# A change to a kernel

A Trainium2 kernel in raw Bass. Each change is traced through the code before it is run; then its result is given, and at the end why.

## The inputs

From the reference program:

~~~python
kernel_name = 'mk_decoder_preln_d2_seqx_r8_ae4f0e'
~~~

The reference program's inputs, by name, type and shape:

~~~text
x: float32 [8, 256, 128]
ctx_1024: float32 [8, 256, 128]
L0_attn_W_q: float32 [128, 128]
L0_attn_W_k: float32 [128, 128]
L0_attn_W_v: float32 [128, 128]
L0_attn_W_o: float32 [128, 128]
L0_xattn_Wq: float32 [128, 128]
L0_xattn_bq: float32 [128]
L0_xattn_Wk: float32 [32, 128]
L0_xattn_bk: float32 [32]
L0_xattn_Wv: float32 [32, 128]
L0_xattn_bv: float32 [32]
L0_xattn_Wo: float32 [128, 128]
L0_xattn_bo: float32 [128]
L0_ffn_W_in: float32 [2040, 128]
L0_ffn_b_in: float32 [2040]
L0_ffn_W_out: float32 [128, 2040]
L1_attn_Wq: float32 [128, 128]
L1_attn_bq: float32 [128]
L1_attn_Wk: float32 [128, 128]
L1_attn_bk: float32 [128]
L1_attn_Wv: float32 [128, 128]
L1_attn_bv: float32 [128]
L1_attn_Wo: float32 [128, 128]
L1_attn_bo: float32 [128]
L1_xattn_Wq: float32 [128, 128]
L1_xattn_bq: float32 [128]
L1_xattn_Wk: float32 [128, 128]
L1_xattn_bk: float32 [128]
L1_xattn_Wv: float32 [128, 128]
L1_xattn_bv: float32 [128]
L1_xattn_We: float32 [128, 256]
L1_xattn_be: float32 [128]
L1_ffn_mosa_router_w: float32 [128, 8]
L1_ffn_mosa_wqkv: float32 [128, 8, 192]
L1_ffn_mosa_wo: float32 [512, 128]
L1_ffn_dense_wqkv: float32 [128, 8, 192]
L1_ffn_dense_wo: float32 [512, 128]
~~~

## The kernel

This version passes the check below. Parts that the changes do not touch are left out, as marked.

~~~python
from contextlib import ExitStack
import numpy as np
import concourse.bass as bass
from concourse import mybir
ALU = mybir.AluOpType
ACT = mybir.ActivationFunctionType
AX_X = mybir.AxisListType.X
F32 = mybir.dt.float32
BF16 = mybir.dt.bfloat16
I32 = mybir.dt.int32
ds = bass.ds
P = 128
B = 8
T = 256
TILES = B * T // P
H = 16
DH = P // H
UNITS = B * H
BPAIRS = B // 2
TAIL = 4
SLOTS = 4
ROUNDS = UNITS // SLOTS
COLS = P // SLOTS
# ... lines 24 to 28 left out
class Sems:
# ... lines 30 to 35 left out
    def clear(self):
        numbers = sorted(s.num for s in self.made.values())
        first = 0
        for i in range(1, len(numbers) + 1):
            if i == len(numbers) or numbers[i] != numbers[i - 1] + 1:
                self.nc.gpsimd.sem_clear(range(numbers[first], numbers[i - 1] + 1))
                first = i
# ... lines 43 to 51 left out
    def step(ins):
        n[0] += 1
        ins.then_inc(chain, 1)
        v.wait_ge(chain, n[0])
# ... lines 56 to 69 left out
def before(i):
    return i + 1
def after(i):
    return i + 2
# ... lines 74 to 82 left out
def prepare_heads(nc, stage, X, ctx_dram, consts, tensors, drams, topk):
    ident = consts["ident"]
    qs, ks, vaug, w, bias, bo, parts = tensors
    w_dram, b_dram, bo_dram, rope_dram = drams
    with ExitStack() as ctx:
        def sb(name, shape, dt=F32):
            return ctx.enter_context(nc.sbuf_tensor(f"{stage}_{name}", shape, dt))
        def bank(name):
            return ctx.enter_context(nc.psum_tensor(f"{stage}_{name}", [P, 2, T], F32))
        sem = Sems(nc, ctx, stage + "p")
# ... lines 93 to 113 left out
        credited = xT_done + xnT_made + v_done + v_made + r_made + d1_made + xn_made + qk_done + part0_made + part1_made + part2_made
# ... lines 115 to 119 left out
        with nc.Block() as block:
# ... lines 121 to 152 left out
            def _(v):
# ... lines 154 to 166 left out
                def rotate_chunk(i, more):
                    if more:
                        normalise_chunk(i + 1)
                    for par in range(2):
# ... lines 171 to 176 left out
                        else:
                            for s in range(2):
                                v.scalar_tensor_tensor(r[:, par, s, :], A[:, s, :], bias[:, 2 * s:2 * s + 1], rope[:, s, :],
                                                       ALU.add, ALU.mult).then_inc(chain, 1)
                                v.scalar_tensor_tensor(r2[:, par, s, :], C[:, s, :], bias[:, 2 * s + 1:2 * s + 2],
                                                       rope[:, 2 + s, :], ALU.add, ALU.mult).then_inc(chain, 1)
                            v.wait_ge(chain, 4)
                            v.sem_clear(chain)
                            v.tensor_tensor(r[:, par], r[:, par], r2[:, par], ALU.add).then_inc(r_made[par], 1)
# ... lines 186 to 188 left out
            def _(act):
# ... lines 190 to 196 left out
                def copy_chunk(i, more):
                    for par in range(2):
                        act.wait_ge(v_done[par], after(i))
                        act.copy(by_batch(vaug)[:, :, ds(i, 1), :, par, 0:DH].rearrange("p k c h d -> p k (c h) d"),
                                 pV[par].rearrange("p k (h d) -> p k h d", d=DH)).then_inc(v_made[par], 1)
# ... lines 202 to 204 left out
                        act.copy(parts[:, ds(i, 1), 0, :, par], r[:, par].unsqueeze(1)).then_inc(part0_made[par], 1)
                    for par in range(2):
                        act.wait_ge(d1_made[par], after(i))
                        act.copy(parts[:, ds(i, 1), 1, :, par], d1[:, par].unsqueeze(1)).then_inc(part1_made[par], 1)
# ... lines 209 to 214 left out
            def _(pe):
# ... lines 216 to 222 left out
                def project_chunk(i, more):
                    for par in range(2):
# ... lines 225 to 227 left out
                        for s in range(2):
                            ins = pe.matmul(pA[par][:, s, :], w[:, 2 * s, :], src[s][:, par, :], start=True, stop=True)
                            if not topk:
# ... lines 231 to 242 left out
def attend_heads(nc, stage, X, consts, tensors, topk, attentions_before):
    ident, ones = consts["ident"], consts["ones"]
    qs, ks, vaug, w, bias, bo, parts = tensors
    with ExitStack() as ctx:
        def sb(name, shape, dt=F32):
            return ctx.enter_context(nc.sbuf_tensor(f"{stage}_{name}", shape, dt))
        def bank(name):
            return ctx.enter_context(nc.psum_tensor(f"{stage}_{name}", [P, 2, T], F32))
        sem = Sems(nc, ctx, stage + "a")
        m8 = sb("m8", [P, SLOTS, 2, 4, 8]) if topk else None
        nmax = sb("nmax", [P, SLOTS, 2])
# ... lines 254 to 303 stand in the diff
            def _(sp):
                for i in range(BPAIRS // 2, BPAIRS):
                    for part in range(3):
                        stack_part(sp, i, part, tensors, consts["stacked"][1])
                sp.wait_ge(consts["stacked"][1], half)
            @block.gpsimd
            def _(pool):
                for s in credited:
                    pool.sem_inc(s, 1)
                pool.memset(vslot[:], 0.0).then_inc(sem("vslot_cleared"), 1)
# ... lines 314 to 322 stand in the diff
                            pool.sem_inc(sem("waited_pool"), 1)
                            pool.tensor_scalar(nmax[:, j, :], m8[:, j, :, 0, 0], -1.0, 0.0, ALU.mult, ALU.add)\
# ... lines 325 to 334 stand in the diff
                    n = 0
                    for rnd in range(TOPK // 8):
                        src = pS[j] if rnd == 0 else rest[:, j]
                        for qt in range(2):
                            if rnd:
# ... lines 340 to 342 left out
                        for qt in range(2):
                            v.wait_ge(chain, n - 1)
                            ins = v.match_replace(rest[:, j, qt, :], m8[:, j, qt, rnd, :], src[:, qt, :], LOW)
                            if n < 4 * TOPK // 8 - 1:
                                ins.then_inc(chain, 1)
                            else:
                                ins.then_inc(topk_done[j], 1)
# ... lines 350 to 381 stand in the diff
                with v.Fori(0, B // TAIL) as i:
                    for j in range(TAIL):
                        units = oall[:, ds(i * (TAIL * H) + j // 2 * 2 * H + j % 2, H, step=2), :, :].rearrange("p h q d -> p q h d")
                        v.wait_ge(oT_done[j], before(i))
                        v.reciprocal(rsum[:, j], units[:, :, :, DH]).then_inc(tail, 1)
                        v.wait_ge(tail, 1)
                        v.sem_clear(tail)
                        v.tensor_tensor(on[:, j], units[:, :, :, 0:DH],
                                        rsum[:, j].unsqueeze(3).broadcast_to([P, 2, H, DH]), ALU.mult).then_inc(norm_done[j], 1)
                    for j in range(TAIL):
                        tiles = X[:, ds(i * (2 * TAIL) + j * 2, 2), :]
                        v.wait_ge(y_done[j], after(i))
# ... lines 394 to 437 stand in the diff
                        act.wait_ge(oT_done[j], after(i))
                        act.wait_ge(y_done[j], before(i))
# ... lines 440 to 493 stand in the diff
                        pe.wait_ge(norm_done[j], after(i))
                        pe.wait_ge(onT_made[j], before(i))
                        for qt in range(2):
                            ins = pe.transpose(pOT[j][:, qt * P:(qt + 1) * P],
                                               on[:, j, qt].rearrange("p h d -> p (h d)"), ident[:])
                        ins.then_inc(oT_done[j], 1)
                    for j in range(TAIL):
                        pe.wait_ge(onT_made[j], after(i))
                        pe.wait_ge(x_done[j], before(i))
                        for qt in range(2):
                            pe.matmul(pY[j][:, qt, :], onT[:, j, qt * P:(qt + 1) * P], w[:, 5, :], start=True, stop=False)
                            ins = pe.matmul(pY[j][:, qt, :], ones[0:1, :], bo[:], start=False, stop=True)
                        ins.then_inc(y_done[j], 1)
        sem.clear()
def head_attention(nc, stage, X, ctx_dram, consts, drams, topk, attentions_before):
    with ExitStack() as ctx:
        def sb(name, shape, dt=F32):
            return ctx.enter_context(nc.sbuf_tensor(f"{stage}_{name}", shape, dt))
        tensors = (
            consts["qs"],
            consts["ks"],
            sb("vaug", [P, 2, UNITS, DH + 1]),
# ... lines 516 to 518 left out
            sb("parts", [P, BPAIRS, 3, 2, 2, T], BF16),
        )
        prepare_heads(nc, stage, X, ctx_dram, consts, tensors, drams, topk)
        attend_heads(nc, stage, X, consts, tensors, topk, attentions_before)
DEPTH = 7
# ... lines 524 to 529 stand in the diff
          slice(level(7).start + 512, WIDTH)]
NCHUNK = -(-WIDTH // P)
def tree_ffn(nc, stage, X, consts, drams):
    ident = consts["ident"]
    win_dram, bin_dram, wout_dram = drams
    with ExitStack() as ctx:
        def sb(name, shape, dt=F32):
            return ctx.enter_context(nc.sbuf_tensor(f"{stage}_{name}", shape, dt))
        def bank(name):
            return ctx.enter_context(nc.psum_tensor(f"{stage}_{name}", [P, 512], F32))
        sem = Sems(nc, ctx, stage)
# ... lines 541 to 544 left out
        win = sb("win", [P, WIDTH])
        wout = sb("wout", [P, NCHUNK, P])
        b3 = consts["qs"][0:3].rearrange("p u n -> p (u n)")[:, 0:WIDTH]
        ones3 = sb("ones3", [3, P], BF16)
        xn = sb("xn", [P, 2, P])
        xnT = sb("xnT", [P, 2, P])
# ... lines 551 to 558 stand in the diff
        pY = bank("pY")
        def pair(name):
            return [sem(f"{name}{i}") for i in range(2)]
        xn_made, xT_done, xnT_made, y_done, x_done = (pair(n) for n in ("xn_made", "xT_done", "xnT_made", "y_done", "x_done"))
        logits, silu_made, decided, masked, aT_done, aT_made = (
            [pair(f"{n}{c}_") for c in range(4)] for n in ("logits", "silu", "decided", "masked", "aT_done", "aT_made"))
        credited = xn_made + xT_done + xnT_made + y_done + x_done + sum(
            logits + silu_made + decided[:2] + masked + aT_done + aT_made, [])
        def tiles(eng, step, finish):
            step(0, 0, None, 1)
            step(0, 1, 0, 0)
            with eng.Fori(1, TILES // 2) as i:
                step(i, 0, i - 1, 1)
                step(i, 1, i, 0)
            finish(TILES // 2 - 1, 1)
        def chunk_groups(g):
            return range(4 * g, 4 * g + 4)
        def rows(k):
            return min(P, WIDTH - k * P)
        with nc.Block() as block:
# ... lines 579 to 591 stand in the diff
                for s in credited:
                    pool.sem_inc(s, 1)
                pool.memset(ones3[:], 1.0).then_inc(sem("ones3_made"), 1)
# ... lines 595 to 607 stand in the diff
                chain = sem("path_chain")
                def start(i, par):
                    v.wait_ge(xT_done[par], before(i))
                    v.tensor_scalar(xn[:, par], X[:, ds(i * 2 + par, 1), :], mean[:, ds(i * 2 + par, 1)],
                                    rstd[:, ds(i * 2 + par, 1)], ALU.subtract, ALU.mult).then_inc(xn_made[par], 1)
                def end(i, par):
                    n = 0
                    for d in range(DEPTH):
# ... lines 616 to 627 left out
                        v.tensor_tensor(path[:, par, up.start:mid], path[:, par, lv], path[:, par, mid:up.stop],
                                        ALU.subtract).then_inc(chain, 1)
                        n += 1
                        if d >= DEPTH - 2:
                            v.wait_ge(chain, n)
                            v.sem_inc(decided[c][par], 1)
                    v.sem_clear(chain)
                    for c in range(4):
# ... lines 636 to 641 stand in the diff
                def step(i, par, before_i, before_par):
# ... lines 643 to 650 stand in the diff
                    act.wait_ge(xT_done[par], after(i))
                    act.wait_ge(logits[3][par], before(i))
                    act.copy(xnT[:, par], pX[:, 0:P]).then_inc(xnT_made[par], 1)
                    for c in range(4):
# ... lines 655 to 658 left out
                        act.activation(acts[:, par, CHUNKS[c]], pL[c][:, 0:size], ACT.Silu).then_inc(silu_made[c][par], 1)
                def end(i, par):
                    for g in range(4):
                        act.wait_ge(aT_done[g][par], after(i))
                        if g == 0:
                            act.wait_ge(y_done[par], before(i))
                        for k in chunk_groups(g)[-1:]:
                            n = rows(k)
                        if n == P:
                            ins = act.copy(actsT[:, par, 4 * g:4 * g + 4, :].rearrange("p k n -> p (k n)"), pT[g % 2][:])
                        else:
                            act.copy(actsT[:, par, 4 * g:4 * g + 3, :].rearrange("p k n -> p (k n)"), pT[g % 2][:, 0:3 * P])
                            ins = act.copy(actsT[0:n, par, 4 * g + 3, :], pT[g % 2][0:n, 3 * P:4 * P])
                        ins.then_inc(aT_made[g][par], 1)
                def step(i, par, before_i, before_par):
                    start(i, par)
                    if before_i is not None:
                        end(before_i, before_par)
                tiles(act, step, end)
            @block.tensor
            def _(pe):
                pe.wait_ge(sem("w_in"), 48)
                pe.wait_ge(sem("b3_in"), 48)
                pe.wait_ge(sem("ones3_made"), 1)
                def start(i, par, before_i, before_par):
# ... lines 684 to 686 left out
                    pe.transpose(pX[:, 0:P], xn[:, par], ident[:]).then_inc(xT_done[par], 1)
                    pe.wait_ge(xnT_made[par], after(i))
                    for c in range(4):
# ... lines 690 to 693 left out
                        pe.matmul(pL[c][:, 0:size], ones3[:], b3[:, CHUNKS[c]], start=False, stop=True).then_inc(logits[c][par], 1)
                def end(i, par):
# ... lines 696 to 705 left out
                    pe.wait_ge(x_done[1 - par], after(i - 1) if par == 0 else after(i))
# ... lines 707 to 711 left out
                    ins.then_inc(y_done[par], 1)
                def step(i, par, before_i, before_par):
                    start(i, par, before_i, before_par)
                    if before_i is not None:
                        end(before_i, before_par)
                tiles(pe, step, end)
        sem.clear()
def entangled_attention(nc, stage, X, ctx_dram, consts, drams):
    ident, ones = consts["ident"], consts["ones"]
    w_dram, b_dram, bvrow_dram = drams
    with ExitStack() as ctx:
        def sb(name, shape, dt=F32):
            return ctx.enter_context(nc.sbuf_tensor(f"{stage}_{name}", shape, dt))
        def bank(name):
            return ctx.enter_context(nc.psum_tensor(f"{stage}_{name}", [P, 2, T], F32))
        sem = Sems(nc, ctx, stage)
# ... lines 728 to 740 left out
        vaug = sb("vaug", [P, 2, 2, P + 1])
        entT = sb("entT", [P, 2, T])
        nmax = sb("nmax", [P, 2, 2])
        prob = sb("prob", [P, 2, 2, T])
        probT = sb("probT", [P, 2, 2, T])
        rsum = sb("rsum", [P, 2, 2])
        pX, pQK, pVT, pV, pE, pS, pPT, pO = (bank(n) for n in ("pX", "pQK", "pVT", "pV", "pE", "pS", "pPT", "pO"))
# ... lines 748 to 764 left out
        with nc.Block() as block:
# ... lines 766 to 777 left out
            def _(v):
# ... lines 779 to 795 left out
                def end(i, par):
# ... lines 797 to 813 left out
            def _(act):
# ... lines 815 to 825 left out
                def end(i, par):
                    act.wait_ge(nmax_made[par], after(i))
                    act.wait_ge(t_done[par], before(i))
                    for qt in range(2):
                        ins = act.activation(prob[:, par, qt, :], pS[:, qt, :], ACT.Exp, bias=nmax[:, par, qt:qt + 1])
                    ins.then_inc(exp_done[par], 1)
# ... lines 832 to 835 left out
            def _(pe):
# ... lines 837 to 860 left out
                def end(i, par):
# ... lines 862 to 885 left out
HW = 64
K = T // 8
MASKED = -1e30
def route_tokens(nc, stage, X, consts, shared, drams):
    ident = consts["ident"]
    xn_all, xnT_all, slots = shared
    with ExitStack() as ctx:
        def sb(name, shape, dt=F32):
            return ctx.enter_context(nc.sbuf_tensor(f"{stage}r_{name}", shape, dt))
        def bank(name):
            return ctx.enter_context(nc.psum_tensor(f"{stage}r_{name}", [P, 2, T], F32))
        sem = Sems(nc, ctx, stage + "r")
        ROWS = NH * B
# ... lines 899 to 905 left out
        scores = sb("scores", [ROWS, T])
# ... lines 907 to 948 left out
                def step(ins):
                    n[0] += 1
                    ins.then_inc(chain, 1)
                    v.wait_ge(chain, n[0])
# ... lines 953 to 1000 left out
def dense_heads(nc, stage, X, consts, shared, drams):
    ident = consts["ident"]
    xn_all, xnT_all, slots = shared
    HP = NH // 2
    with ExitStack() as ctx:
        def sb(name, shape, dt=F32):
            return ctx.enter_context(nc.sbuf_tensor(f"{stage}d_{name}", shape, dt))
        def bank(name, shape=(P, 2, T)):
            return ctx.enter_context(nc.psum_tensor(f"{stage}d_{name}", list(shape), F32))
        sem = Sems(nc, ctx, stage + "d")
# ... lines 1011 to 1013 left out
        identb = sb("identb", [P, P], BF16)
        causal = sb("causal", [P, P], BF16)
# ... lines 1016 to 1018 left out
        vaug = sb("vaug", [P, 2, 2, 2, HW + 1])
        nmax = sb("nmax", [P, 2, 2, 2])
        prob = sb("prob", [P, 2, 2, 2, T])
        probT = sb("probT", [P, 2, 3, P])
        rsum = sb("rsum", [P, 2, 2, 2])
        on = sb("on", [P, 2, HP, 2, HW])
        onT = sb("onT", [P, 2, HP, P])
        pA, pC, pV, pPT, pO, pM = (bank(n) for n in ("pA", "pC", "pV", "pPT", "pO", "pM"))
        pS = bank("pS", (P, 2, 2, T))
# ... lines 1028 to 1034 left out
        t_done, probT_made = (t0_done, t1_done), (probT0_made, probT1_made)
        batch_names = ("xb_made", "oT0_done", "oT1_done", "onT0_made", "onT1_made", "y_done", "x_done")
        bmade = {n: sem(n) for n in batch_names}
        xb_made, oT0_done, oT1_done, onT0_made, onT1_made, y_done, x_done = (bmade[n] for n in batch_names)
        BLOCKS = ((0, 0), (0, 1), (1, 1))
        def near(b, hp):
            b, hp = b + hp // HP, hp % HP
            return b, hp, b * 2 + hp // 2, hp % 2
# ... lines 1043 to 1055 left out
        with nc.Block() as block:
# ... lines 1057 to 1083 left out
            def _(v):
# ... lines 1085 to 1091 left out
                def maxima(b, hp, i, par):
                    v.wait_ge(s_done[par], after(i))
                    v.wait_ge(exp_done[par], before(i))
                    v.tensor_reduce(nmax[:, par, 0, :], pS[:, :, 0, 0:P], AX_X, ALU.max, negate=True)
                    v.tensor_reduce(nmax[:, par, 1, :], pS[:, :, 1, :], AX_X, ALU.max, negate=True).then_inc(nmax_made[par], 1)
                def evacuate(b, hp, i, par):
                    _, _, li, lp = near(b, hp - 1)
                    v.wait_ge(t_done[1][par], after(i))
                    v.wait_ge(o_done[lp], after(li))
                    v.tensor_copy(probT[:, 1], flatPT).then_inc(probT_made[1][par], 1)
# ... lines 1102 to 1113 left out
                def add(b):
                    v.wait_ge(y_done, after(b))
                    v.tensor_tensor(X[:, ds(b * 2, 2), :], X[:, ds(b * 2, 2), :], pM[:, :, 0:P], ALU.add).then_inc(x_done, 1)
                def step(b, hp, first, last):
                    if follows(b) and hp == 2:
                        lift(b - 1)
                    maxima(*near(b, hp))
                    if not last:
                        tables(*near(b, hp + 1))
                    if not first:
                        evacuate(*near(b, hp - 1))
                        normalise(*near(b, hp - 1))
                    if follows(b) and hp == 3:
                        add(b - 1)
                def finish(b):
                    evacuate(*near(b, -1))
                    normalise(*near(b, -1))
                    lift(b - 1)
                    add(b - 1)
# ... lines 1133 to 1135 left out
            def _(act):
                def place_v(b, hp, i, par):
                    act.wait_ge(v_done[par], after(i))
                    act.wait_ge(o_done[par], before(i))
                    act.copy(vaug[:, par, :, :, 0:HW], pV[:, :, 0:P].rearrange("p k (x d) -> p k x d", x=2)).then_inc(v_made[par], 1)
                def exponentials(b, hp, i, par):
                    act.wait_ge(nmax_made[par], after(i))
                    act.wait_ge(t_done[1][par], before(i))
                    for x in range(2):
                        for qt in range(2):
                            n = (qt + 1) * P
                            ins = act.activation(prob[:, par, x, qt, 0:n], pS[:, x, qt, 0:n], ACT.Exp, bias=nmax[:, par, qt, x:x + 1])
                    ins.then_inc(exp_done[par], 1)
                def evacuate(b, hp, i, par):
                    _, _, li, lp = near(b, hp - 1)
                    act.wait_ge(t_done[0][par], after(i))
                    act.wait_ge(o_done[lp], after(li))
                    act.copy(probT[:, 0], flatPT).then_inc(probT_made[0][par], 1)
                def lift(b):
                    act.wait_ge(oT0_done, after(b))
                    act.wait_ge(y_done, before(b))
                    act.copy(onT[:, 0], pM[:].rearrange("p a (k q) -> p (a k) q", k=2)).then_inc(onT0_made, 1)
                def step(b, hp, first, last):
                    if follows(b) and hp == 1:
                        lift(b - 1)
                    exponentials(*near(b, hp))
                    if not first:
                        evacuate(*near(b, hp - 1))
                    if not last:
                        place_v(*near(b, hp + 1))
                def finish(b):
                    evacuate(*near(b, -1))
                    lift(b - 1)
                place_v(*near(0, 0))
                units(act, step, finish)
            @block.tensor
            def _(pe):
                pe.wait_ge(sem("w_in"), 48)
                pe.wait_ge(sem("mask_made"), 4)
                def project_qk(b, hp, i, par):
                    _, _, li, lp = near(b, hp - 1)
                    pe.wait_ge(r2_made[lp], after(li))
                    for s in range(2):
                        pe.matmul(pA[:, s, :], w[:, 2 * s, hp, :], xnT_all[:, ds(b * T, T)], start=True, stop=True)
                        ins = pe.matmul(pC[:, s, :], w[:, 2 * s + 1, hp, :], xnT_all[:, ds(b * T, T)], start=True, stop=True)
                    ins.then_inc(qk_done[par], 1)
                def project_v(b, hp, i, par):
                    _, _, li, lp = near(b, hp - 1)
                    if hp == 0:
                        pe.wait_ge(xb_made, after(b))
                    pe.wait_ge(v_made[lp], after(li))
                    for kt in range(2):
                        ins = pe.matmul(pV[:, kt, 0:P], xb[:, kt * P:(kt + 1) * P], w[:, 4, hp, :], start=True, stop=True)
                    ins.then_inc(v_done[par], 1)
                def scores(b, hp, i, par):
# ... lines 1191 to 1205 stand in the diff
                        _, _, li, lp = near(b, hp - 1)
                        pe.wait_ge(exp_done[par], after(i))
                        pe.wait_ge(probT_made[1][lp], after(li))
                    else:
                        pe.wait_ge(probT_made[0][par], after(i))
                    for j, (kt, qt) in enumerate(BLOCKS):
                        ins = pe.transpose(flatPT[:, j, :], prob[:, par, x, qt, kt * P:(kt + 1) * P], ident[:])
                    ins.then_inc(t_done[x][par], 1)
                def products(b, hp, i, par):
                    _, _, li, lp = near(b, hp - 1)
                    pe.wait_ge(v_made[par], after(i))
                    pe.wait_ge(on_made[lp], after(li))
                    for x in range(2):
                        pe.wait_ge(probT_made[x][par], after(i))
                        pe.matmul(o[:, 0, x, :], probT[:, x, 0, :], vaug[:, par, 0, x, :], start=True, stop=True)
                        pe.matmul(o[:, 1, x, :], probT[:, x, 1, :], vaug[:, par, 0, x, :], start=True, stop=False)
                        ins = pe.matmul(o[:, 1, x, :], probT[:, x, 2, :], vaug[:, par, 1, x, :], start=False, stop=True)
                    ins.then_inc(o_done[par], 1)
                def turn(b, qt):
                    if qt == 0:
                        pe.wait_ge(on_made[1], b * 2 + 3)
                        pe.wait_ge(x_done, before(b))
# ... lines 1228 to 1233 left out
                def project_out(b):
# ... lines 1235 to 1238 left out
                    ins.then_inc(y_done, 1)
# ... lines 1240 to 1256 left out
                def finish(b):
                    transposes(*near(b, -1), 0)
                    transposes(*near(b, -1), 1)
                    products(*near(b, -1))
                    turn(b - 1, 0)
                    turn(b - 1, 1)
                    project_out(b - 1)
# ... lines 1264 to 1267 left out
def sparse_heads(nc, stage, X, consts, shared, drams):
    ident = consts["ident"]
    xn_all, xnT_all, slots = shared
    with ExitStack() as ctx:
        def sb(name, shape, dt=F32):
            return ctx.enter_context(nc.sbuf_tensor(f"{stage}m_{name}", shape, dt))
        def bank(name):
            return ctx.enter_context(nc.psum_tensor(f"{stage}m_{name}", [P, 2, T], F32))
        sem = Sems(nc, ctx, stage + "m")
# ... lines 1277 to 1280 left out
        identb = sb("identb", [P, P], BF16)
# ... lines 1282 to 1289 left out
        vaug = sb("vaug", [P, 2, HW + 1])
        nmax = sb("nmax", [P, 2])
        prob = sb("prob", [P, 2, P])
        probT = sb("probT", [P, 2, P])
# ... lines 1294 to 1298 left out
        pG, pQ, pQs, pV, pS, pT, pO, pY = (bank(n) for n in ("pG", "pQ", "pQs", "pV", "pS", "pT", "pO", "pY"))
# ... lines 1300 to 1308 left out
        with nc.Block() as block:
# ... lines 1310 to 1368 left out
                    v.tensor_reduce(nmax[:], pS[:, :, 0:P], AX_X, ALU.max, negate=True).then_inc(made["nmax_made"], 1)
# ... lines 1370 to 1372 left out
                    v.tensor_copy(probT[:], pT[:, :, 0:P]).then_inc(made["probT_made"], 1)
# ... lines 1374 to 1385 left out
                    v.tensor_tensor(X[:, ds(b * 2, 2), :], X[:, ds(b * 2, 2), :], pY[:, :, 0:P], ALU.add).then_inc(made["x_done"], 1)
# ... lines 1387 to 1422 left out
            def _(pe):
# ... lines 1424 to 1455 left out
                def project_v(b):
                    pe.wait_ge(made["v_made"], before(b))
                    for n in range(NH):
                        rows = slice(n % 4 * K, n % 4 * K + K)
                        ins = pe.matmul(pV[rows, n // 4, 0:HW], xgT[:, n * K:(n + 1) * K], w[:, n, 4, :], start=True, stop=True,
                                        skip_group_check=True)
                    ins.then_inc(made["v_done"], 1)
                def step(b, more):
# ... lines 1464 to 1494 left out
                    for n in range(NH):
                        rows = slice(n % 4 * K, n % 4 * K + K)
                        ins = pe.matmul(pG[rows, n // 4, 0:P], avT[:, n // 4, rows], wo[:, n, :], start=True, stop=True,
                                        skip_group_check=True)
# ... lines 1499 to 1524 left out
def build(nc, ins, out, stages=(1, 2, 3, 4, 5, 6)):
    with ExitStack() as ctx:
        def sb(name, shape, dt=F32):
            return ctx.enter_context(nc.sbuf_tensor(name, shape, dt))
        X = sb("X", [P, TILES, P])
        ident = sb("ident", [P, P])
        ones = sb("ones", [P, P])
        stack_ctx = ExitStack()
        qs = stack_ctx.enter_context(nc.sbuf_tensor("qs", [P, UNITS, T], BF16))
        ks = stack_ctx.enter_context(nc.sbuf_tensor("ks", [P, UNITS, T], BF16))
# ... lines 1535 to 1592 left out
def lay_out(x):
# ... lines 1594 to 1605 left out
    def rows(q, k, v, swap):
# ... lines 1607 to 1651 left out
    ins = {k: nc.dram_tensor(f"in_{k}", v.shape, mybir.dt.from_np(v.dtype), kind="ExternalInput").ap()
           for k, v in arrays.items()}
# ... lines 1654 to 1657 left out
~~~

## The check

Each version is built for the chip and then run in the instruction-level simulator with its race detector on. The run must end, and the outputs must be finite and agree with the reference within bounds. A version can fail by a data race, a semaphore race, a deadlock, NaN or inf, wrong values, a read of memory that it has not written, or a refusal by the build. The simulator fills memory that was never written with NaN and refuses most reads of bytes that still belong to an earlier tile.

## Change 1, to the kernel above

~~~diff
--- before.py
+++ after.py
@@ -254,50 +254,55 @@
         prob = sb("prob", [P, SLOTS, 2, T])
         rest = sb("rest", [P, SLOTS, 2, T]) if topk else None
         prest = sb("prest", [P, 2, 2, T]) if topk else None
-        probT = sb("probT", [P, SLOTS, 2, T])
+        SETS = 1 if topk else 2
+        probT = [sb(f"probT{c}", [P, SLOTS, 2, T]) for c in range(SETS)]
         vslot = sb("vslot", [P, 2, SLOTS, COLS])
         oT = sb("oT", [P, T])
         oall = parts[:, 0:BPAIRS // 2].rearrange("p c t s a n -> p (c t s a n)").bitcast(F32)[:, 0:UNITS * 2 * (DH + 1)]\
             .rearrange("p (u q d) -> p u q d", q=2, d=DH + 1)
         rsum = sb("rsum", [P, TAIL, 2, H])
         on = prob[:, 0:TAIL, :, 0:P].rearrange("p j q (h d) -> p j q h d", d=DH)
-        onT = probT[:, 0:TAIL, 0, :]
+        onT = probT[0][:, 0:TAIL, 0, :]
         pS = [bank(f"pS{i}") for i in range(SLOTS)]
-        pPT = [bank(f"pPT{i}") for i in range(2)]
-        bankO, bankQ = bank("pO"), bank("pQ")
+        banksPT = [bank(f"pPT{i}") for i in range(3)]
+        pPT, last_use = [banksPT[i] for i in (0, 1, 2, 1)], (4, 2, 4, 2)
+        bankO = bank("pO")
         pO = bankO[:, 0, :]
-        pQ = bankQ[:, :, 0:P]
+        pQ = bankO[:, 1, :].rearrange("p (q c) -> p q c", q=2)
         pOT = [t[:, 0, :] for t in pS]
-        pY = [t[:, :, 0:P] for t in pPT + [bankO, bankQ]]
-        s_done, nmax_made, exp_done, p_made, t_done, probT_made, pv_done, topk_done = (
+        pY = [t[:, :, 0:P] for t in banksPT + [bankO]]
+        s_done, nmax_made, exp_done, p_made, t_done, probT_made, topk_done = (
             [sem(f"{n}{j}") for j in range(SLOTS)]
-            for n in ("s_done", "nmax_made", "exp_done", "p_made", "t_done", "probT_made", "pv_done", "topk_done"))
-        v_placed = [sem(f"v_placed{j}") for j in range(SLOTS)]
-        o_lifted, o_turned, o_kept = sem("o_lifted"), sem("o_turned"), sem("o_kept")
+            for n in ("s_done", "nmax_made", "exp_done", "p_made", "t_done", "probT_made", "topk_done"))
+        v_placed, pv_done, o_lifted, o_turned, o_kept = sem("v_placed"), sem("pv_done"), sem("o_lifted"), sem("o_turned"), sem("o_kept")
         norm_done, oT_done, onT_made, y_done, x_done = (
             [sem(f"{n}{j}") for j in range(TAIL)] for n in ("norm_done", "oT_done", "onT_made", "y_done", "x_done"))
-        credited = (s_done + nmax_made + exp_done + p_made + t_done + probT_made + pv_done + topk_done + v_placed
-                    + [o_lifted, o_turned, o_kept] + norm_done + oT_done + onT_made + y_done + x_done)
+        credited = (s_done + nmax_made + exp_done + p_made + t_done + probT_made + topk_done
+                    + [v_placed, pv_done, o_lifted, o_turned, o_kept] + norm_done + oT_done + onT_made + y_done + x_done)
         dve_evacuates = () if topk else (0, 2)
-        def near(i, j):
-            return i + j // SLOTS, j % SLOTS
+        def near(i, j, c):
+            return i + j // SLOTS, j % SLOTS, (c + j // SLOTS) % SETS
+        def set_free(i):
+            return before(i) if SETS == 1 else i
         def keep(i, copy):
             copy(oall[:, ds(i * SLOTS, SLOTS), :, :].rearrange("p a q d -> p q a d"),
                  pQ.rearrange("p q (a d) -> p q a d", a=SLOTS)[:, :, :, 0:DH + 1]).then_inc(o_kept, 1)
         def rounds(eng, step, finish, pause=None):
             for j in range(SLOTS):
-                step(0, j, True, False)
+                step(0, j, 0, True, False)
+            def middle(k):
+                for c in (1, 0):
+                    for j in range(SLOTS):
+                        step(k * 2 + (1 if c else 2), j, c % SETS, False, False)
             if pause:
-                with eng.Fori(1, ROUNDS // 2 - 1) as i:
-                    for j in range(SLOTS):
-                        step(i, j, False, False)
+                with eng.Fori(0, ROUNDS // 4 - 1) as k:
+                    middle(k)
                 pause()
-            with eng.Fori(ROUNDS // 2 - 1 if pause else 1, ROUNDS - 1) as i:
-                for j in range(SLOTS):
-                    step(i, j, False, False)
+            with eng.Fori(ROUNDS // 4 - 1 if pause else 0, ROUNDS // 2 - 1) as k:
+                middle(k)
             for j in range(SLOTS):
-                step(ROUNDS - 1, j, False, True)
-            finish(ROUNDS - 1)
+                step(ROUNDS - 1, j, 1 % SETS, False, True)
+            finish(ROUNDS - 1, 1 % SETS)
         half = 16 * 2 * len(TERMS) * BPAIRS // 2 * (attentions_before + 1)
         with nc.Block() as block:
             @block.sync
@@ -314,9 +319,6 @@
                 pool.wait_ge(sem("vslot_cleared"), 1)
                 with pool.Fori(0, ROUNDS) as i:
                     for j in range(SLOTS):
-                        pool.wait_ge(pv_done[j], before(i))
-                        pool.tensor_copy(vslot[:, :, j, 0:DH + 1].unsqueeze(2), vaug[:, :, ds(i * SLOTS + j, 1), :])\
-                            .then_inc(v_placed[j], 1)
                         if topk:
                             pool.wait_ge(topk_done[j], after(i))
                             pool.wait_ge(exp_done[j], before(i))
@@ -325,10 +327,14 @@
                                 .then_inc(nmax_made[j], 1)
                             pool.wait_ge(exp_done[j], after(i))
                             pool.tensor_tensor(prob[:, j], prob[:, j], prest[:, j % 2], ALU.subtract).then_inc(p_made[j], 1)
+                        if j == 1:
+                            pool.wait_ge(pv_done, before(i))
+                            ins = pool.tensor_copy(vslot[:, :, :, 0:DH + 1], vaug[:, :, ds(i * SLOTS, SLOTS), :])
+                            ins.then_inc(v_placed, 1)
             @block.vector
             def _(v):
                 chain = sem("topk_chain")
-                def largest(i, j):
+                def largest(i, j, c):
                     v.wait_ge(s_done[j], after(i))
                     v.wait_ge(exp_done[j], before(i))
                     v.sem_inc(sem("waited_dve"), 1)
@@ -350,32 +356,32 @@
                             n += 1
                     v.wait_ge(chain, 4 * TOPK // 8 - 1)
                     v.sem_clear(chain)
-                def maxima(i, j):
+                def maxima(i, j, c):
                     v.wait_ge(s_done[j], after(i))
                     v.wait_ge(exp_done[j], before(i))
                     v.tensor_reduce(nmax[:, j, :], pS[j][:], AX_X, ALU.max, negate=True).then_inc(nmax_made[j], 1)
-                def evacuate(i, j):
+                def evacuate(i, j, c):
                     if j in dve_evacuates:
                         v.wait_ge(t_done[j], after(i))
-                        v.wait_ge(pv_done[j], before(i))
-                        v.tensor_copy(probT[:, j], pPT[j % 2][:]).then_inc(probT_made[j], 1)
+                        v.wait_ge(pv_done, set_free(i))
+                        v.tensor_copy(probT[c][:, j], pPT[j][:]).then_inc(probT_made[j], 1)
                 search = largest if topk else maxima
-                def step(i, j, first, last):
+                def step(i, j, c, first, last):
                     if not last or j + 2 < SLOTS:
-                        search(*near(i, j + 2))
+                        search(*near(i, j + 2, c))
                     if not first or j > 0:
-                        evacuate(*near(i, j - 1))
+                        evacuate(*near(i, j - 1, c))
                     if not first and j == 3:
                         keep_round(i - 1)
                 def keep_round(i):
                     if not topk:
                         v.wait_ge(o_turned, after(i))
                         keep(i, v.tensor_copy)
-                def finish(i):
-                    evacuate(i, SLOTS - 1)
+                def finish(i, c):
+                    evacuate(i, SLOTS - 1, c)
                     keep_round(i)
-                search(0, 0)
-                search(0, 1)
+                search(0, 0, 0)
+                search(0, 1, 0)
                 rounds(v, step, finish)
                 v.wait_ge(o_kept, after(ROUNDS - 1))
                 tail = sem("tail_chain")
@@ -394,44 +400,44 @@
                         v.tensor_tensor(tiles, tiles, pY[j], ALU.add).then_inc(x_done[j], 1)
             @block.scalar
             def _(act):
-                def exponentials(i, j):
+                def exponentials(i, j, c):
                     act.wait_ge(nmax_made[j], after(i))
                     act.wait_ge(t_done[j], before(i))
                     if topk:
-                        li, lj = near(i, j - 2)
+                        li, lj, _ = near(i, j - 2, c)
                         act.wait_ge(p_made[lj], after(li))
                         for qt in range(2):
                             act.activation(prest[:, j % 2, qt, :], rest[:, j, qt, :], ACT.Exp, bias=nmax[:, j, qt:qt + 1])
                     for qt in range(2):
                         ins = act.activation(prob[:, j, qt, :], pS[j][:, qt, :], ACT.Exp, bias=nmax[:, j, qt:qt + 1])
                     ins.then_inc(exp_done[j], 1)
-                def evacuate(i, j):
+                def evacuate(i, j, c):
                     if j not in dve_evacuates:
                         act.wait_ge(t_done[j], after(i))
-                        act.wait_ge(pv_done[j], before(i))
-                        act.copy(probT[:, j], pPT[j % 2][:]).then_inc(probT_made[j], 1)
+                        act.wait_ge(pv_done, set_free(i))
+                        act.copy(probT[c][:, j], pPT[j][:]).then_inc(probT_made[j], 1)
                 def lift(i):
-                    act.wait_ge(pv_done[SLOTS - 1], after(i))
+                    act.wait_ge(pv_done, after(i))
                     act.wait_ge(o_turned, before(i))
                     act.copy(oT[:], pO).then_inc(o_lifted, 1)
                 def keep_round(i):
                     if topk:
                         act.wait_ge(o_turned, after(i))
                         keep(i, act.copy)
-                def step(i, j, first, last):
+                def step(i, j, c, first, last):
+                    if not last or j + 1 < SLOTS:
+                        exponentials(*near(i, j + 1, c))
                     if not first and j == 2:
                         lift(i - 1)
-                    if not last or j + 1 < SLOTS:
-                        exponentials(*near(i, j + 1))
                     if not first or j > 0:
-                        evacuate(*near(i, j - 1))
+                        evacuate(*near(i, j - 1, c))
                     if not first and j == 3:
                         keep_round(i - 1)
-                def finish(i):
-                    evacuate(i, SLOTS - 1)
+                def finish(i, c):
+                    evacuate(i, SLOTS - 1, c)
                     lift(i)
                     keep_round(i)
-                exponentials(0, 0)
+                exponentials(0, 0, 0)
                 rounds(act, step, finish)
                 with act.Fori(0, B // TAIL) as i:
                     for j in range(TAIL):
@@ -440,54 +446,53 @@
                         act.activation(onT[:, j], pOT[j], ACT.Identity, bias=bias[:, 4:5]).then_inc(onT_made[j], 1)
             @block.tensor
             def _(pe):
-                def scores(i, j):
+                def scores(i, j, c):
                     pe.wait_ge(exp_done[j], before(i))
                     unit = ds(i * SLOTS + j, 1)
                     for qt in range(2):
                         ins = pe.matmul(pS[j][:, qt, :], qs[0:KROWS, unit, qt * P:(qt + 1) * P],
                                         ks[0:KROWS, unit, :], start=True, stop=True)
                     ins.then_inc(s_done[j], 1)
-                def transposes(i, j):
+                def transposes(i, j, c):
                     pe.wait_ge((p_made if topk else exp_done)[j], after(i))
-                    li, lj = near(i, j - 2)
+                    li, lj, _ = near(i, j - last_use[j], c)
                     pe.wait_ge(probT_made[lj], after(li))
                     for kt in range(2):
                         for qt in range(2):
-                            ins = pe.transpose(pPT[j % 2][:, kt, qt * P:(qt + 1) * P], prob[:, j, qt, kt * P:(kt + 1) * P], ident[:])
+                            ins = pe.transpose(pPT[j][:, kt, qt * P:(qt + 1) * P], prob[:, j, qt, kt * P:(kt + 1) * P], ident[:])
                     ins.then_inc(t_done[j], 1)
-                def products(i, j):
-                    pe.wait_ge(probT_made[j], after(i))
-                    pe.wait_ge(v_placed[j], after(i))
-                    if j == 0:
-                        pe.wait_ge(o_lifted, before(i))
+                def products(i, c):
+                    pe.wait_ge(o_kept, before(i))
+                    pe.wait_ge(v_placed, after(i))
+                    for j in range(SLOTS):
+                        pe.wait_ge(probT_made[j], after(i))
                     for kt in range(2):
-                        ins = pe.matmul(pO[j * COLS:(j + 1) * COLS, :], vslot[:, kt, j, :], probT[:, j, kt, :],
-                                        start=(kt == 0), stop=(kt == 1), skip_group_check=True)
-                    ins.then_inc(pv_done[j], 1)
+                        for j in range(SLOTS):
+                            ins = pe.matmul(pO[j * COLS:(j + 1) * COLS, :], vslot[:, kt, j, :], probT[c][:, j, kt, :],
+                                            start=(kt == 0), stop=(kt == 1), skip_group_check=True)
+                    ins.then_inc(pv_done, 1)
                 def turn(i):
                     pe.wait_ge(o_lifted, after(i))
-                    pe.wait_ge(o_kept, before(i))
                     for qt in range(2):
                         ins = pe.transpose(pQ[:, qt, :], oT[:, qt * P:(qt + 1) * P], ident[:])
                     ins.then_inc(o_turned, 1)
-                def step(i, j, first, last):
+                def step(i, j, c, first, last):
                     if not last or j + 3 < SLOTS:
-                        scores(*near(i, j + 3))
+                        scores(*near(i, j + 3, c))
                     if not first and j == 3:
                         turn(i - 1)
-                    transposes(i, j)
-                    if not first or j >= 2:
-                        products(*near(i, j - 2))
-                def finish(i):
-                    products(i, SLOTS - 2)
-                    products(i, SLOTS - 1)
+                    transposes(i, j, c)
+                    if not first and j == 0:
+                        products(i - 1, (c + 1) % SETS)
+                def finish(i, c):
+                    products(i, c)
                     turn(i)
                 def second_half():
                     pe.wait_ge(consts["stacked"][1], half)
                 pe.wait_ge(consts["zeroed"], consts["zeroed_by"])
                 pe.wait_ge(consts["stacked"][0], half)
                 for j in range(3):
-                    scores(0, j)
+                    scores(0, j, 0)
                 rounds(pe, step, finish, second_half)
                 with pe.Fori(0, B // TAIL) as i:
                     for j in range(TAIL):
@@ -524,6 +529,7 @@
 TREES = 8
 NODES = 2 ** (DEPTH + 1) - 1
 WIDTH = TREES * NODES
+BROWS = 120
 def level(d):
     return slice(TREES * (2 ** d - 1), TREES * (2 ** (d + 1) - 1))
 CHUNKS = [slice(0, level(5).stop), level(6), slice(level(7).start, level(7).start + 512),
@@ -551,8 +557,8 @@
         acts = sb("acts", [P, 2, WIDTH])
         path = sb("path", [P, 2, WIDTH], BF16)
         actsT = sb("actsT", [P, 2, NCHUNK, P])
-        brow = actsT[0:1, 0].rearrange("p k n -> p (k n)")[:, 0:WIDTH]
-        bparts = acts[0:1].rearrange("p a n -> p (a n)").bitcast(BF16)[:, 0:3 * WIDTH].rearrange("p (c n) -> p c n", c=3)
+        bspread = sb("bspread", [BROWS, WIDTH // BROWS])
+        bparts = sb("bparts", [BROWS, 3, WIDTH // BROWS], BF16)
         pL = [bank(f"pL{c}") for c in range(4)]
         pX = bank("pX")
         pT = [bank(f"pT{c}") for c in range(2)]
@@ -579,13 +585,13 @@
             @block.sync
             def _(sp):
                 sp.dma_start(win[:], win_dram).then_inc(sem("w_in"), 16)
-                sp.dma_start(brow, bin_dram).then_inc(sem("b_in"), 16)
+                sp.dma_start(bspread[:], bin_dram.rearrange("a (p n) -> (a p) n", p=BROWS)).then_inc(sem("b_in"), 16)
                 full = (NCHUNK - 1) * P
                 sp.dma_start(wout[:, 0:NCHUNK - 1, :], wout_dram[0:full, :].rearrange("(k p) n -> p k n", p=P)).then_inc(sem("w_in"), 16)
                 sp.dma_start(wout[0:WIDTH - full, NCHUNK - 1, :], wout_dram[full:WIDTH, :]).then_inc(sem("w_in"), 16)
                 sp.wait_ge(sem("b_split"), 4)
                 for i in range(3):
-                    sp.dma_start(b3[i:i + 1, :], bparts[0:1, i, :]).then_inc(sem("b3_in"), 16)
+                    sp.dma_start(b3[i:i + 1, :].rearrange("a (p n) -> a p n", p=BROWS), bparts[:, i, :]).then_inc(sem("b3_in"), 16)
                 sp.wait_ge(sem("b3_in"), 48)
             @block.gpsimd
             def _(pool):
@@ -595,13 +601,13 @@
                 pool.memset(path[:, :, level(0)], 1.0).then_inc(sem("root_made"), 1)
                 split = sem("b_split")
                 pool.wait_ge(sem("b_in"), 16)
-                pool.tensor_copy(bparts[0:1, 0, :], brow).then_inc(split, 1)
+                pool.tensor_copy(bparts[:, 0, :], bspread[:]).then_inc(split, 1)
                 pool.wait_ge(split, 1)
-                pool.tensor_tensor(brow, brow, bparts[0:1, 0, :], ALU.subtract).then_inc(split, 1)
+                pool.tensor_tensor(bspread[:], bspread[:], bparts[:, 0, :], ALU.subtract).then_inc(split, 1)
                 pool.wait_ge(split, 2)
-                pool.tensor_copy(bparts[0:1, 1, :], brow).then_inc(split, 1)
+                pool.tensor_copy(bparts[:, 1, :], bspread[:]).then_inc(split, 1)
                 pool.wait_ge(split, 3)
-                pool.tensor_tensor(bparts[0:1, 2, :], brow, bparts[0:1, 1, :], ALU.subtract).then_inc(split, 1)
+                pool.tensor_tensor(bparts[:, 2, :], bspread[:], bparts[:, 1, :], ALU.subtract).then_inc(split, 1)
             @block.vector
             def _(v):
                 layernorm_stats(v, sem, X, stats, mean, rstd, lntmp)
@@ -636,6 +642,7 @@
                         v.wait_ge(silu_made[c][par], after(i))
                         v.tensor_tensor(acts[:, par, CHUNKS[c]], acts[:, par, CHUNKS[c]], path[:, par, CHUNKS[c]],
                                         ALU.mult).then_inc(masked[c][par], 1)
+                def add(i, par):
                     v.wait_ge(y_done[par], after(i))
                     v.tensor_tensor(X[:, ds(i * 2 + par, 1), :], X[:, ds(i * 2 + par, 1), :], pY[:, 0:P].unsqueeze(1),
                                     ALU.add).then_inc(x_done[par], 1)
@@ -643,8 +650,14 @@
                     start(i, par)
                     if before_i is not None:
                         end(before_i, before_par)
+                    if not (isinstance(i, int) and i == 0):
+                        add(i - 1, par)
+                def finish(i, par):
+                    end(i, par)
+                    add(i, 0)
+                    add(i, 1)
                 v.wait_ge(sem("root_made"), 1)
-                tiles(v, step, end)
+                tiles(v, step, finish)
             @block.scalar
             def _(act):
                 def start(i, par):
@@ -1191,15 +1204,14 @@
                     _, _, li, lp = near(b, hp - 1)
                     pe.wait_ge(r_made[par], after(i))
                     pe.wait_ge(exp_done[lp], after(li))
-                    for x in range(2):
-                        rows = slice(x * HW, (x + 1) * HW)
-                        for qt in range(2):
-                            n = (qt + 1) * P
-                            q = r[rows, par, 0, qt * P:(qt + 1) * P]
-                            if qt:
-                                pe.matmul(pS[:, x, qt, 0:P], q, r[rows, par, 1, 0:P], start=True, stop=True)
-                            pe.matmul(pS[:, x, qt, n - P:n], q, r[rows, par, 1, n - P:n], start=True, stop=False)
-                            ins = pe.matmul(pS[:, x, qt, n - P:n], identb[:], causal[:], start=False, stop=True)
+                    for qt in range(2):
+                        for kt in range(qt + 1):
+                            for x in range(2):
+                                rows = slice(x * HW, (x + 1) * HW)
+                                pe.matmul(pS[:, x, qt, kt * P:(kt + 1) * P], r[rows, par, 0, qt * P:(qt + 1) * P],
+                                          r[rows, par, 1, kt * P:(kt + 1) * P], start=True, stop=(kt < qt))
+                        for x in range(2):
+                            ins = pe.matmul(pS[:, x, qt, qt * P:(qt + 1) * P], identb[:], causal[:], start=False, stop=True)
                     ins.then_inc(s_done[par], 1)
                 def transposes(b, hp, i, par, x):
                     if x == 0:
~~~

### Trace

1. The hunks in order.
 - Attention setup: `probT` becomes a list of `SETS` tensors. Three `banksPT` and one `bankO` replace two `pPT`, `pO` and `pQ`. `pv_done` and `v_placed` become single semaphores. `rounds` is unrolled by two with a set index `c`.
 - Pool: one four-slot copy to `vslot` per round, at `j == 1`.
 - DVE, ACT and PE: `c` is threaded through, ACT does `exponentials` before `lift`, and `products` covers a whole round.
 - Tree FFN: `bspread` and `bparts` are spread over 120 partitions, and the residual add moves out of `end` into `add`.
 - Dense heads: the score matmuls are reordered with `x` innermost.

2. Space. Without topk the second set adds 4*2*256*4 = 8192 bytes. The topk variant already holds `rest` 8192, `prest` 4096 and `m8` 1024 beside one `probT`, which is more, so growth stays under a size that already fitted. PSUM is 4 + 3 + 1 = 8 banks of 2 KiB, exactly the eight.

3. Do the rounds match? ROUNDS = 32. Round 0 uses c=0. `middle(k)` gives rounds 2k+1 (c=1) and 2k+2 (c=0). Without a pause k = 0..14 covers 1..30, and round 31 has c=1. With the pause k = 0..6 covers 1..14, then 15..30. Before the pause the furthest scores are `near(14, 6)` = (15,2), unit 62, inside the first half of 64. Unit 64 is first read at round 15, j=1, after `second_half`. Rounds and sets agree.

4. Can a transpose overwrite an unread `pPT`? Slots 0, 1, 2, 3 use banks 0, 1, 2, 1, with `last_use` (4,2,4,2). j=0 waits for (i-1,0). j=1 gets 1-2=-1, hence (i-1,3), the last user of bank 1. j=2 waits for (i-1,2), and j=3 for (i,1). Each is the true previous user; at i=0 `after(-1)`=1 is met by the credit.

5. Is a `probT` set free when rewritten? `pv_done` starts at 1 and `products(k)` raises it to k+2. With two sets round i reuses the set of round i-2, whose products give exactly i, the value of `set_free(i)`. For i=0 the wait is for 0, trivially true with nothing to protect. With one set `before(i)` = i+1 means `products(i-1)`. The set read is `(c + 1) % SETS`: round 1 with c=1 reads set 0, and `finish` reads set 1 for round 31. Evacuation through `near(i, -1, c)` steps c back as well.

6. `pO` and `pQ` now share a bank, so are two engines ever on it at once? `products(i)` waits for `o_kept` >= i+1, which is `keep(i-1)`. That followed `turn(i-1)` through `o_turned`, which followed `lift(i-1)` through `o_lifted`, so the removed `o_lifted` wait is implied. `lift(i)` follows `pv_done`, `turn(i)` follows `lift(i)`, and `keep(i)` follows `turn(i)`. All accesses form one chain.

7. Does a start flag spoil an open sum there? All four kt=0 matmuls come before the kt=1 ones, so four groups are open in the bank. The PSUM page of the Trainium skill states that the clear covers the bank on only the 32-partition quadrants written; slot j writes partitions 32j..32j+31. Each group owns its quadrant. Transposes into `pQ` run with no group open.

8. `vslot`: both sides of the copy are [128,2,4,9]. It waits for `pv_done` >= i+1 (`products(i-1)`), and `products(i)` waits for `v_placed` >= i+2. Columns 9..31 keep the memset's zero. Pool touches SBUF only.

9. Deadlock without topk, middle round i. PE at j=0 does scores (i,3), transposes (i,0), then `products(i-1)`, which needs `probT_made[3]` of i-1. ACT makes it at step (i,0) after `exponentials(i,1)`. Its maxima came from DVE step (i-1,3), from scores of PE step (i-1,2). `keep(i-2)` is the last item of DVE step (i-1,3), after PE's `turn(i-2)` in its own step (i-1,3), whose lift is in ACT step (i-1,2). Everything points backwards.

10. Deadlock with topk. Pool at (i,1) makes `nmax`, waits for the exponentials, subtracts, and only then waits for `products(i-1)`. Those products need ACT step (i,0), where `exponentials(i,1)` wants `nmax` (already issued by Pool) and `p_made` of (i-1,3), already past. ACT's `evacuate(i,0)` at step (i,1) wants `products(i-1)`, issued at PE step (i,0). `exponentials(i,2)` just before it needs Pool's (i,2) work, released by the same products. `keep(i-2)` on ACT at step (i-1,3) follows `turn(i-2)` on PE. No cycle.

11. Last round and tail. `products(31)` needs `keep(30)` from step (31,3); `turn(31)`, `lift(31)` and `keep(31)` follow, so `o_kept` reaches 33, the DVE's wait. `onT` overlays `probT[0]`: ACT writes it after `oT_done`, from PE transposes behind all products, and matmuls complete in order. `pY[3]` overlays `bankO` and follows `o_kept` through `norm_done`; `pY[0..2]` follow the `probT_made` waits of `products(31)`.

12. Tree bias. WIDTH = 8*255 = 2040 = 120*17. `bspread` is loaded under `b_in`, which the first Pool read waits for; every later Pool read follows the matching `b_split` wait, and the three DMAs follow `b_split` 4. The destination is [1,120,17] and the source [120,17], the same 2040 elements in the same order. Would the unit dimension be refused? The Trainium skill does not say; its descriptor-splitting rule goes by the slowest dimension not of size 1, which is 120 on both sides. A small risk remains. The destination steps inside one partition, as it should.

13. Delayed add. DVE step (1,0) does `start(1,0)`, `end(0,1)`, `add(0,0)`; step (1,1) does `add(0,1)`; `finish` does `end(7,1)`, `add(7,0)`, `add(7,1)`. PE `end(0,1)` waits for `x_done[0]` >= 2, from `add(0,0)`, which needs `y_done[0]` from PE `end(0,0)` in the earlier step. `end(0,1)` on DVE visibly waits for `silu_made`, produced in `start`, not for PE's `end(0,1)`. At the end `add(7,0)` releases PE's `end(7,1)`, then `add(7,1)` follows. `pY` is never overwritten unread, and `start(i)` reads X's tile before its add. The waits in lines 616 to 627 and 696 to 704 are not shown.

14. Dense scores. `pS` is [2,2,256] fp32, so x selects one of two 2 KiB banks. The neighbouring x=0 and x=1 matmuls use row halves 0-63 and 64-127 but write different banks, which meets the row-tile warning. For qt=1, kt=0 closes, then kt=1 starts in each bank, and the `identb` matmul adds to those columns before any other start there. Clearing bits of finished columns keeps their data. `s_done` sits on the last matmul, and completion is in order.

15. Weighing: no suspicion survived as a fault. The riskiest new access is `pQ` beside `pO` in one bank, closed by `pe.wait_ge(o_kept, before(i))`. The remaining doubt is the unit dimension in the bias DMA and the unseen tree lines. The forecast is that the version passes.

Verdict before the run: it passes the check (chance of passing: 84 in 100).

### Result

The version passed the check.

## Why change 1 passed

A near version deadlocked:

~~~text
DeadlockException: Deadlock detected!
simulate(): machine quiescent with 5 timeline(s) still parked — deadlock:
  Core 0: PL waits for PE, PE waits for PL.
  The program has branches, so an instruction said to be still to come may never run.
  Core 0: PL is stuck at I-9932 (FusedRegOps, just before kernel.py:324): s4a_pv_done (Sem244) is 1 and must be >= 2. PE I-6425 (Matmult, kernel.py:471) would add 1, but comes 16 instructions after I-6404, where PE is stuck; 5 more instructions would add to it.
[cut]
~~~

From that version to this one (the hunks that bear on the fault; one other is left out):

~~~diff
--- before.py
+++ after.py
@@ -321,7 +320,4 @@
                 with pool.Fori(0, ROUNDS) as i:
                     for j in range(SLOTS):
-                        pool.wait_ge(pv_done, before(i))
-                        pool.tensor_copy(vslot[:, :, j, 0:DH + 1].unsqueeze(2), vaug[:, :, ds(i * SLOTS + j, 1), :])\
-                            .then_inc(v_placed[j], 1)
                         if topk:
                             pool.wait_ge(topk_done[j], after(i))
@@ -332,4 +328,8 @@
                             pool.wait_ge(exp_done[j], after(i))
                             pool.tensor_tensor(prob[:, j], prob[:, j], prest[:, j % 2], ALU.subtract).then_inc(p_made[j], 1)
+                        if j == 1:
+                            pool.wait_ge(pv_done, before(i))
+                            ins = pool.tensor_copy(vslot[:, :, :, 0:DH + 1], vaug[:, :, ds(i * SLOTS, SLOTS), :])
+                            ins.then_inc(v_placed, 1)
             @block.vector
             def _(v):
@@ -464,7 +464,7 @@
                 def products(i, c):
                     pe.wait_ge(o_kept, before(i))
+                    pe.wait_ge(v_placed, after(i))
                     for j in range(SLOTS):
                         pe.wait_ge(probT_made[j], after(i))
-                        pe.wait_ge(v_placed[j], after(i))
                     for kt in range(2):
                         for j in range(SLOTS):
~~~

The place most likely to break is Pool's wait for `pv_done` inside the topk loop. In round i it waits for `products(i-1)`, which PE issues in step (i,0) behind `transposes(i,0)`. With topk that transpose waits for `p_made[0]` of round i, which Pool itself must produce.

The near version put `pool.wait_ge(pv_done, before(i))` at the top of every slot. At i=1, j=0 Pool needs `pv_done` >= 2; the credit alone gives 1, as the message prints. Pool's subtraction for (1,0) stands behind that wait, while PE likely sits at I-6404 in `transposes(1,0)`, waiting for `p_made[0]`. The message confirms "PL waits for PE, PE waits for PL" and places the `pv_done` increment 16 instructions further on; it does not name PE's wait.

`if j == 1:` after the `p_made` increments removes the cycle. Pool first finishes slots 0 and 1, so `transposes(i,0)` passes and ACT's `exponentials(i,1)`, which precedes its `evacuate(i-1,3)`, also gets its `nmax`. `products(i-1)` can then issue and free `vslot`.

The deciding rule comes from the code: each queue runs in order, so a wait must not precede work that its own release needs.

On a chip. No chip run of this version is shown, and a pass in the simulator leaves that open.

The trace in hindsight. The forecast was right. Step 10 decided it: Pool "subtracts, and only then waits for `products(i-1)`". It follows the ACT side and leaves out the direct link, `transposes(i,0)` before `products(i-1)` and its `p_made[0]` wait, which is the likely one in the near version. The pass settles, for the builder and simulator, step 12's doubt about the unit dimension in the bias DMA, and step 13's doubt about the tree waits in left-out lines; step 13 was the only one to name the lines, not printed, that it rested on.

To carry over. When a buffer-free wait is moved or merged on an in-order queue, list what the awaited instruction itself waits for, through the other engines' queues, and check that none of it is produced by later work on the waiting queue.
